# A change to a kernel

A Trainium2 kernel in raw Bass. Each change is traced through the code before it is run; then its result is given, and at the end why.

## The inputs

The reference program's inputs, by name, type and shape:

~~~text
x: float32 [8, 512, 256]
ctx_1024: float32 [8, 512, 256]
mask_1x1xSxS2_bk0: bool [1, 1, 512, 512]
L0_attn_Wq_down: float32 [256, 1024]
L0_attn_Wk_down: float32 [256, 1024]
L0_attn_Wv_down: float32 [256, 1024]
L0_attn_Wq_up_c: float32 [64, 8]
L0_attn_Wq_up_e: float32 [64, 8]
L0_attn_Wk_up_c: float32 [64, 8]
L0_attn_Wk_up_e: float32 [64, 8]
L0_attn_Wv_up: float32 [64, 16]
L0_attn_Wc: float32 [256, 256]
L0_xattn_w_q: float32 [256, 256]
L0_xattn_b_q: float32 [256]
L0_xattn_w_k: float32 [256, 256]
L0_xattn_b_k: float32 [256]
L0_xattn_w_v: float32 [256, 256]
L0_xattn_b_v: float32 [256]
L0_xattn_w_o: float32 [256, 256]
L0_xattn_b_o: float32 [256]
L0_ffn_router_w: float32 [256, 8]
L0_ffn_router_b: float32 [8]
L0_ffn_w1: float32 [8, 256, 1024]
L0_ffn_b1: float32 [8, 1024]
L0_ffn_w2: float32 [8, 1024, 256]
L0_ffn_b2: float32 [8, 256]
~~~

## The kernel

This version passes the check below. Parts that the changes do not touch are left out, as marked.

~~~python
import concourse.bass as bass
from concourse import mybir
from contextlib import ExitStack
F32 = mybir.dt.float32
F32R = mybir.dt.float32r
BF16 = mybir.dt.bfloat16
I32 = mybir.dt.int32
U8 = mybir.dt.uint8
ALU = mybir.AluOpType
ACT = mybir.ActivationFunctionType
AX = mybir.AxisListType
P = 128
B, S, C = 8, 512, 256
H, DH = 16, 16
LAT = 64
TT = S // P
KT = C // P
GROUPS, GH = 4, 4
PAIRS = H // 2
TURNS = 2 * B
NG = TURNS * GROUPS
SPAN = 16 * GROUPS
# ... lines 23 to 28 left out
BIG = float(2 ** 30)
EPS = 1e-5
E_N, DFF, CAP = 8, 1024, 512
NT = B * TT
# ... lines 33 to 36 left out
M_KINDS = ("xt", "qk", "v", "mt", "og", "ot", "y", "xt3", "lg", "bo")
def is_cross(t):
    return t >= B
def turned_by_vector(s):
    return s[0] == "qk" and s[1] == 0 and s[3] == 1
def pooled(s):
    return s[0] == "qk" and (not is_cross(s[1]) or s[2] == 0) and not turned_by_vector(s)
# ... lines 44 to 50 stand in the diff
    at = {}
    def put(u, *step):
        at.setdefault(u, []).append(step)
    for g in range(NG):
        for kt in range(TT):
# ... lines 56 to 60 left out
    for g in range(NG):
# ... lines 62 to 64 left out
        put(16 * g - 7, "shift", g)
        if not is_cross(g // GROUPS):
            for kt in range(TT):
                put(16 * g + 4 * kt + 5, "tri", g, kt)
        put(16 * (g + 1) + 15, "og", g)
# ... lines 70 to 82 stand in the diff
            put(far + (65, 66, 75, 76)[i], "stack", t, i // 2, i % 2)
        put(near + 11, "v", t, 0)
        put(near + 15, "v", t, 1)
        put(own + 50, "resload", t)
        put(after + 3, "ot", t, 0)
# ... lines 88 to 91 left out
        if is_cross(t):
            put(far + (40 if t == B else 20), "split", t)
            put(far - SPAN + 46 if t > B else far + 30, "cload", t)
            put(own + 58, "bias", t)
            put(after + 33, "ln3", t)
            put(after + 45, "table", t)
            put(after + 47, "xt3", t, 0)
            put(after + 51, "xt3", t, 1)
# ... lines 100 to 111 left out
    for u in list(at):
        for s in at[u]:
            if s[0] in M_KINDS and second_reader(s):
                put(u + (0 if s[0] == "xt" and s[1] < 2 else 2), "rest", *s)
    return [s for u in sorted(at) for s in sorted(at[u], key=lambda s: ORDER.get(s[0], len(ORDER)))]
def ordinals(steps, of):
    place = {}
    for s in steps:
        if of(s):
            place[s] = len(place)
    return place
STEPS = program()
M = ordinals(STEPS, lambda s: s[0] in M_KINDS)
BY_M = sorted(M, key=M.get)
HI = ordinals(STEPS, high_first)
FREED = ordinals([s[1:] if s[0] == "rest" else s for s in STEPS if not (s[0] in M_KINDS and second_reader(s))],
                 lambda s: s[0] in M_KINDS and not by_scalar(s))
PO = ordinals(STEPS, pooled)
def attention(nc, x_in, x1, x_out, table, dram, ident, identb, logits):
    ctx = ExitStack()
    with ctx:
        def sb(n, shape, dt):
            return ctx.enter_context(nc.sbuf_tensor(n, shape, dt))
        def sem(n):
            return ctx.enter_context(nc.semaphore(n))
# ... lines 137 to 140 left out
        xin = sb("xin", [P, TT, C], F32)
        xres = sb("xres", [P, TT, C], F32)
        xn = sb("xn", [P, TT, C], F32)
        stats = sb("stats", [P, 2, TT, 6], F32)
        mv = sb("mv", [P, 2, TT, 2], F32)
        lnw = sb("lnw", [P, 2, 4, TT], F32)
# ... lines 147 to 216 left out
        pool_prep = sem("pool_prep")
# ... lines 218 to 227 left out
        pool_chain = sem("pool_chain")
        dve_chain = sem("dve_chain")
        xn_ready = sem("xn_ready")
# ... lines 231 to 234 left out
        m_ready = sem("m_ready")
# ... lines 236 to 246 left out
        pv_done = sem("pv_done")
# ... lines 248 to 277 left out
        def _(sp):
            def xload(t):
                if t > 0:
                    sp.wait_ge(xn_ready, t)
                if is_cross(t):
                    sp.wait_ge(stored, 16 * (t - B + 1))
                sp.dma_start(xin[:, :, :], x_v[t // B][t % B]).then_inc(x_loaded, 16)
# ... lines 285 to 301 left out
            for s in STEPS:
# ... lines 303 to 305 left out
                elif kind == "stack":
                    t, side, r = s[1:]
                    qk = ("qk", t, side, r)
# ... lines 309 to 316 left out
                    elif pooled(qk):
                        sp.wait_ge(q_pool, PO[qk] + 1)
# ... lines 319 to 348 left out
                elif kind == "table":
                    t = s[1]
                    sp.wait_ge(xn3_ready, t - B + 1)
                    sp.dma_start(x_v[3][t - B][:, :, 0:C], xn[:, :, :]).then_inc(rows_stored, 16)
# ... lines 353 to 373 left out
                elif kind == "key":
# ... lines 375 to 377 left out
                    for r in range(2):
                        row = 64 * r + KEY_ROW
                        sp.dma_start(kst[row:row + 1, buf, :, :].bitcast(F32),
                                     key_dram.unsqueeze(1).to_broadcast([1, PAIRS, S])).then_inc(key_row, 16)
# ... lines 382 to 384 left out
        def _(pool):
# ... lines 386 to 389 left out
            nc.gpsimd.memset(tri[:, :], 0.0).then_inc(pool_prep, 1)
            pool.wait_ge(pool_prep, 1)
            nc.gpsimd.affine_select(out=tri[:, S - P:S], in_=tri[:, S - P:S], compare_op=ALU.is_ge, fill=-BIG, base=0,
                                    pattern=[[-1, P]], channel_multiplier=1).then_inc(pool_prep, 1)
            chain = [0]
            def link(ins):
                chain[0] += 1
                ins.then_inc(pool_chain, 1)
                pool.wait_ge(pool_chain, chain[0])
            def deviation(i):
                v, y, a = (lnw[:, i, k, :] for k in range(3))
                link(nc.gpsimd.tensor_scalar(out=v, in0=mv[:, i, :, 1], scalar1=1.0, scalar2=EPS, op0=ALU.mult, op1=ALU.add))
                link(nc.gpsimd.tensor_tensor(out=y, in0=v, in1=half_neg[:, :], op=ALU.pow))
                link(nc.gpsimd.tensor_tensor(out=a, in0=y, in1=y, op=ALU.mult))
                link(nc.gpsimd.tensor_tensor(out=a, in0=a, in1=v, op=ALU.mult))
                link(nc.gpsimd.tensor_scalar(out=a, in0=a, scalar1=-0.5, scalar2=1.5, op0=ALU.mult, op1=ALU.add))
                link(nc.gpsimd.tensor_tensor(out=y, in0=y, in1=a, op=ALU.mult))
            def normalize(x, i, done):
                for t in range(TT):
                    last = nc.gpsimd.tensor_scalar(out=xn[:, t, :], in0=x[:, t, :], scalar1=mv[:, i, t, 0:1],
                                                   scalar2=lnw[:, i, 1, t:t + 1], op0=ALU.subtract, op1=ALU.mult)
                last.then_inc(done, 1)
            def split(hi, lo, src, done):
                link(nc.gpsimd.tensor_scalar(out=hi, in0=src, scalar1=1.0, scalar2=0.0, op0=ALU.mult, op1=ALU.add))
                nc.gpsimd.tensor_tensor(out=lo, in0=src, in1=hi.bitcast(F32), op=ALU.subtract).then_inc(done, 1)
            def run(steps):
                for s in steps:
                    kind = s[0]
# ... lines 418 to 424 stand in the diff
                        if t - 4 >= B:
                            pool.wait_ge(m_ready, M[("xt3", t - 4, 1)] + 1)
                            pool.wait_ge(rows_stored, 16 * (t - 4 - B + 1))
                        normalize(xin, 0, xn_ready)
                    elif kind == "ln3":
# ... lines 430 to 432 left out
                        pool.wait_ge(m_ready, M[("xt", ahead, 1)] + 1)
                        if t > B:
                            pool.wait_ge(m_ready, M[("xt3", t - 1, 1)] + 1)
# ... lines 436 to 441 left out
                    elif kind == "rotate" and pooled(("qk",) + s[1:]):
                        s = ("qk",) + s[1:]
                        t, side, r = s[1:]
                        if is_cross(t):
                            pool.wait_ge(h_done, HI[s] + 1)
                            link(nc.gpsimd.tensor_tensor(out=rope[:, r, :], in0=rope[:, r, :], in1=some_key[:, :], op=ALU.mult))
                        else:
                            evicted(pool, s)
                            src, turn = (rope_of(s)[:, i, :] for i in range(2))
                            link(nc.gpsimd.tensor_tensor(out=turn, in0=turn, in1=sinb, op=ALU.mult))
                            link(nc.gpsimd.tensor_tensor(out=src, in0=src, in1=turn, op=ALU.add))
                    elif kind == "split_qk" and pooled(("qk",) + s[1:]):
# ... lines 454 to 456 left out
                        src = rope[:, r, :] if is_cross(t) else rope_of(("qk",) + s[1:])[:, 0, :]
                        split(qk_h[:, side, r, :], qk_l[:, side, r, :], src, q_pool)
                    elif kind == "tri":
# ... lines 460 to 462 left out
                        nc.gpsimd.affine_select(out=own, in_=own, compare_op=ALU.is_ge, fill=0.0, base=0,
                                                pattern=[[0, GH], [1, P]], channel_multiplier=-1).then_inc(tri_done, 1)
                    elif kind == "split":
                        t = s[1]
                        pool.wait_ge(c_loaded, 16 * (t - B + 1))
                        if t > B:
                            pool.wait_ge(m_ready, M[("v", t - 1, 1)] + 1)
                        split(ct_h[:, :, :], ct_l[:, :, :], craw[:, :, :], ct_split)
                    elif kind == "wsplit":
                        i = s[1]
                        used = (("qk", B - 1, 1, 1), ("v", B - 1, 1), ("y", B - 1, 1))[i]
                        pool.wait_ge(w_raw, (32, 48, 64)[i])
                        pool.wait_ge(m_ready, M[used] + 1)
                        if i == 0:
                            for side in range(2):
                                link(nc.gpsimd.tensor_scalar(out=wqk[:, 0, side, :, :], in0=craw[:, side, :].rearrange("p (a c) -> p a c", a=KT),
                                                             scalar1=1.0, scalar2=0.0, op0=ALU.mult, op1=ALU.add))
                                last = nc.gpsimd.tensor_tensor(out=wqk[:, 1, side, :, :], in0=craw[:, side, :].rearrange("p (a c) -> p a c", a=KT),
                                                               in1=wqk[:, 0, side, :, :].bitcast(F32), op=ALU.subtract)
# ... lines 482 to 495 left out
            nc.gpsimd.memset(vals[:, :, :, :].rearrange("p a b c -> p (a b c)"), 1.0).then_inc(pool_prep, 1)
# ... lines 497 to 500 left out
        def _(pe):
# ... lines 502 to 528 left out
            def run(steps, masked):
                for s in steps:
# ... lines 531 to 535 left out
                    if kind == "pv":
# ... lines 537 to 552 left out
                        if kt == TT - 1 and j == GH - 1:
                            last.then_inc(pv_done, 1)
# ... lines 555 to 595 left out
                    elif kind in ("xt", "xt3"):
                        t, k = s[1:]
                        if kind == "xt":
                            pe.wait_ge(xn_ready, t + 1)
# ... lines 600 to 604 left out
                        for tt in range(TT):
                            if kind == "xt3" and t == TURNS - 1 and k == 0:
                                if tt < TT - 1:
                                    pe.wait_ge(xn3_last, tt + 1)
# ... lines 609 to 631 left out
                    elif kind == "v":
# ... lines 633 to 638 left out
                        for i in range(2):
                            tt = 2 * s[2] + i
# ... lines 641 to 661 left out
                    elif kind == "y":
# ... lines 663 to 668 left out
                        for i in range(2):
                            tt = 2 * s[2] + i
                            last = three(bank[:, i * C:(i + 1) * C], lambda p, k: wo[:, p, k, :], slice(0, C),
                                         ot_h, ot_l, slice(tt * P, (tt + 1) * P), True)
                    if kind in M_KINDS:
                        last.then_inc(m_ready, 1)
# ... lines 675 to 700 left out
            with pe.If(varies == 0):
                run(STEPS[turn:], False)
            with pe.If(varies != 0):
                for s in STEPS[turn:]:
                    run([s], s[0] in ("st", "p1") and is_cross(s[1] // GROUPS))
        @block.scalar
        def _(act):
            def clear(buf):
                for rows, value, done in ((kst, zero, kst_zero), (qst, unit, qst_ones)):
                    for half in range(2):
                        nc.scalar.activation(rows[:, buf, 4 * half:4 * half + 4, :], value[:, :].unsqueeze(2).to_broadcast([P, 4, S]),
# ... lines 712 to 727 left out
            first = STEPS.index(("xt", 0, 1)) + 1
            scores = STEPS.index(("st", 0, 0, 0))
            def step(s):
                kind = s[0]
                if kind == "st":
# ... lines 733 to 735 left out
                    nc.scalar.activation(probs[:, kt, j, 0:n], ps_st[:, i % 2, 0:n], ACT.Exp,
                                         scale=float(DH) ** -0.5).then_inc(exp_done, 1)
                elif kind == "pv" and s[2:] == (TT - 1, GH - 1):
                    g = s[1]
                    act.wait_ge(pv_done, g + 1)
                    if g > 0:
                        act.wait_ge(m_ready, M[("og", g - 1)] + 1)
                    nc.scalar.activation(oraw[:, :], ps_o[:, :], ACT.Copy).then_inc(o_raw, 1)
                elif high_first(s):
                    bank = m_bank(s)
                    act.wait_ge(m_ready, M[s] + 1)
                    if kind == "xt":
# ... lines 748 to 750 left out
                    elif kind == "xt3":
                        t, k = s[1:]
                        if t > B:
                            act.wait_ge(m_ready, M[("lg", t - 1, 1)] + 1)
                        elif k == 0:
                            act.wait_ge(m_ready, M[("bo",)] + 1)
                            act.wait_ge(w_ready, 3)
# ... lines 758 to 764 stand in the diff
                        last.then_inc(h_done, 1)
                    elif kind == "qk" and s[2] == 0:
                        t, side, r = s[1:]
                        act.wait_ge(q_pool, PO[s] - 1)
                        nc.scalar.activation(rope[:, r, :], bank, ACT.Identity, bias=bqk[:, side, r:r + 1]).then_inc(h_done, 1)
                    else:
                        t, side, r = s[1:]
                        act.wait_ge(stacked, 16 * STACK_DMAS * t)
                        nc.scalar.activation(qk_h[:, side, r, :], bank, ACT.Identity, bias=bqk[:, side, r:r + 1]).then_inc(h_done, 1)
            for s in STEPS[:first]:
# ... lines 775 to 780 left out
            for s in STEPS[first:scores]:
# ... lines 782 to 786 left out
            for k in range(KT):
                last = nc.scalar.activation(bv_wide[:, k, :], half_neg[:, 0:1].to_broadcast([P, P]), ACT.Identity, bias=bv[:, k:k + 1], scale=0.0)
            last.then_inc(bv_spread, 1)
            for s in STEPS[scores:]:
                step(s)
        @block.vector
        def _(dve):
            chain = [0]
            def link(ins):
                chain[0] += 1
                ins.then_inc(dve_chain, 1)
                dve.wait_ge(dve_chain, chain[0])
# ... lines 799 to 804 left out
            def run(steps):
                for s in steps:
                    kind = s[0]
                    if kind in ("ln", "ln3"):
                        t = s[1]
                        i = 0 if kind == "ln" else 1
                        src, done = ((xin, stats_ready), (xres, stats3_ready))[i]
                        if kind == "ln":
                            dve.wait_ge(x_loaded, 16 * (t + 1))
                            if t > 0:
                                dve.wait_ge(xn_ready, t)
# ... lines 816 to 819 left out
                        for tt in range(TT):
                            last = nc.vector.bn_stats(stats[:, i, tt, :], src[:, tt, :])
                        link(last)
                        for tt in range(TT):
                            last = nc.vector.bn_aggr(mv[:, i, tt, :], stats[:, i, tt, :])
                        last.then_inc(done, 1)
                        if kind == "ln3" and t == TURNS - 1:
                            dve.wait_ge(last_deviation, 1)
                            for tt in range(TT):
                                nc.vector.tensor_scalar(out=xn[:, tt, :], in0=xres[:, tt, :], scalar1=mv[:, 1, tt, 0:1],
                                                        scalar2=lnw[:, 1, 1, tt:tt + 1], op0=ALU.subtract, op1=ALU.mult
                                                        ).then_inc(xn3_last if tt < TT - 1 else xn3_ready, 1)
                    elif kind == "p1":
# ... lines 833 to 837 left out
                        if i == 0:
                            dve.wait_ge(pool_prep, 3)
                        if n == 0 and g >= 2:
                            dve.wait_ge(m_ready, M[("mt", g - 2)] + 1)
                        bank = ps_p1[:, i % 3, 0:keys]
                        if is_cross(g // GROUPS):
                            nc.vector.tensor_reduce(mx[:, g % 2, at:at + 1], bank, AX.X, ALU.max).then_inc(max_done, 1)
                        else:
# ... lines 846 to 851 stand in the diff
                    elif kind not in M_KINDS or high_first(s):
                        continue
                    bank = m_bank(s)
                    dve.wait_ge(m_ready, M[s] + 1)
                    if high_first(s):
                        dve.wait_ge(h_done, HI[s] + 1)
                    if kind in ("xt", "ot"):
                        hi, lo = (xt_h, xt_l) if kind == "xt" else (ot_h, ot_l)
                        nc.vector.tensor_tensor(out=lo[:, s[2], :], in0=bank, in1=hi[:, s[2], :].bitcast(F32),
                                                op=ALU.subtract).then_inc(m_free, 1)
                    elif kind == "qk":
                        t, side, r = s[1:]
                        if turned_by_vector(s):
# ... lines 865 to 868 left out
                            nc.vector.tensor_tensor(out=a, in0=bank, in1=cosb, op=ALU.mult)
# ... lines 870 to 872 left out
                            link(nc.vector.tensor_tensor(out=b, in0=b, in1=sinb, op=ALU.mult))
                            link(nc.vector.tensor_tensor(out=a, in0=a, in1=b, op=ALU.add))
                            link(nc.vector.tensor_copy(qk_h[:, side, r, :], a))
                            nc.vector.tensor_tensor(out=qk_l[:, side, r, :], in0=a, in1=qk_h[:, side, r, :].bitcast(F32),
                                                    op=ALU.subtract).then_inc(q_vector, 1)
                            dve.wait_ge(q_vector, side + 1)
                        elif not is_cross(t):
# ... lines 880 to 884 left out
                            nc.vector.tensor_tensor(out=a, in0=bank, in1=cosb, op=ALU.mult)
                            nc.vector.stream_shuffle(b, bank, [i ^ 8 for i in range(32)]).then_inc(m_free, 1)
                        else:
                            nc.vector.scalar_tensor_tensor(out=qk_l[:, side, r, :], in0=bank, scalar=bqk[:, side, r:r + 1],
                                                           in1=qk_h[:, side, r, :].bitcast(F32), op0=ALU.add,
# ... lines 890 to 897 stand in the diff
                            out = vals[:, t % 2, 2 * s[2] + i, 0:H * VW].rearrange("p (h e) -> p h e", e=VW)[:, :, 0:DH]
                            src = bank[:, i * C:(i + 1) * C].rearrange("p (h d) -> p h d", h=H)
                            last = nc.vector.tensor_copy(out, src)
                        last.then_inc(m_free, 1)
                    elif kind == "bo":
                        nc.vector.tensor_tensor(out=bo[:, :], in0=bank[:, 0:C], in1=bo[:, :], op=ALU.add).then_inc(m_free, 1)
                    elif kind == "lg":
                        at = (s[1] - B) * TT + 2 * s[2]
                        nc.vector.tensor_tensor(out=logits[:, at:at + 2, :], in0=bank[:, 0:2 * E_N].rearrange("p (t e) -> p t e", e=E_N),
                                                in1=rb[:, :].unsqueeze(1).to_broadcast([P, 2, E_N]), op=ALU.add).then_inc(m_free, 1)
                    elif kind == "mt":
                        if s[1] > 0:
                            dve.wait_ge(shifted, 32 * s[1])
                        nc.vector.tensor_scalar(out=shift[:, :], in0=bank[0:16, 0:P], scalar1=-1.0, scalar2=None,
                                                op0=ALU.mult).then_inc(m_free, 1)
                    elif kind == "og":
# ... lines 914 to 918 left out
                        nc.vector.tensor_tensor(
                            out=ocomp[:, :, (g % GROUPS) * GH * DH:(g % GROUPS + 1) * GH * DH].rearrange("p q (j d) -> p q j d", d=DH),
                            in0=bank.rearrange("p (q j d) -> p q j d", q=TT, d=32)[:, :, :, 0:DH],
                            in1=rec[:, g % 2, :].rearrange("p (q j) -> p q j", q=TT).unsqueeze(3).to_broadcast([P, TT, GH, DH]),
                            op=ALU.mult).then_inc(m_free, 1)
                    elif kind == "y":
                        t = s[1]
                        if is_cross(t):
                            dve.wait_ge(res_bias, t - B + 1)
                        else:
                            dve.wait_ge(xres_loaded, 16 * (t + 1))
# ... lines 930 to 936 stand in the diff
                    last = nc.vector.tensor_tensor(out=head_order(wqk[:, 1, i, ct, :]), in0=head_from(turned[i][:, ct * C:(ct + 1) * C]),
                                                   in1=head_order(wqk[:, 0, i, ct, :]).bitcast(F32), op=ALU.subtract)
                last.then_inc(prep_lo, 1)
            first = STEPS.index(("ln", 0)) + 1
            second = STEPS.index(("rest", "xt", 0, 1)) + 1
            third = STEPS.index(("qk", 0, 1, 1)) + 1
            fourth = STEPS.index(("rest", "xt", 1, 1)) + 1
            nc.vector.memset(ones, 1.0)
            run(STEPS[:first])
            dve.wait_ge(mask_loaded, 16)
            mask_link(nc.vector.tensor_scalar(out=mask_ones, in0=mask_u8, scalar1=1.0, scalar2=None, op0=ALU.mult))
            mask_link(nc.vector.tensor_scalar(out=lower_t[:, :, :], in0=mask_u8, scalar1=BIG, scalar2=-BIG, op0=ALU.mult, op1=ALU.add))
# ... lines 949 to 952 left out
            mask_link(nc.vector.tensor_tensor(out=differs, in0=keepers, in1=keep_all, op=ALU.subtract), False)
            dve.wait_ge(mask_mm, 2)
            mask_link(nc.vector.tensor_reduce(vary_sum, ps_m[:, 1, 0:TT], AX.X, ALU.add))
            nc.vector.tensor_scalar(out=vary[0:1, 0:1], in0=vary_sum[0:1, 0:1], scalar1=0.0, scalar2=None, op0=ALU.is_gt)
            mask_link(nc.vector.tensor_scalar(out=alike, in0=vary_sum, scalar1=0.0, scalar2=None, op0=ALU.is_equal))
            mask_link(nc.vector.tensor_tensor(out=key_cols, in0=keepers.unsqueeze(2).to_broadcast([P, TT, P]),
                                              in1=alike.unsqueeze(2).to_broadcast([P, TT, P]), op=ALU.mult), False)
            low_qk(0)
            low_qk(1)
            run(STEPS[first:second])
# ... lines 963 to 972 stand in the diff
            dve.wait_ge(mask_mm, 3)
            mask_link(nc.vector.tensor_copy(key_mask, ps_o[0:1, :]), False)
            run(STEPS[fourth:])
def mixture(nc, out, table, logits, dram, ident, identb):
    ctx = ExitStack()
    with ctx:
        def sb(n, shape, dt):
            return ctx.enter_context(nc.sbuf_tensor(f"moe_{n}", shape, dt))
        def sem(n):
            return ctx.enter_context(nc.semaphore(f"moe_{n}"))
# ... lines 983 to 997 stand in the diff
        begins = sb("begins", [P, 2, 2], F32)
        need = sb("need", [P, 1], F32)
        up_above = sb("up_above", [P, 2, P], F32)
        up_tied = sb("up_tied", [P, 2, P], F32)
        picked = sb("picked", [P, 2, P], F32)
        rank = sb("rank", [P, 2, P], F32)
        place = sb("place", [P, E_N, NT], I32)
        place_hi = sb("place_hi", [P, E_N, NT], I32)
        place_lo = sb("place_lo", [P, E_N, NT], I32)
        one = sb("one", [P, P], F32)
        before = sb("before", [P, P], BF16)
        own_row = sb("own_row", [P, E_N], BF16)
        same = sb("same", [P, P], BF16)
# ... lines 1011 to 1013 left out
        iota = sb("iota", [P, HI], I32)
        tile_no = sb("tile_no", [P, NT], I32)
        part_no = sb("part_no", [P, 1], F32)
        part_i = sb("part_i", [P, 1], I32)
        hot_hi = sb("hot_hi", [P, 2, NT, HI], BF16)
        hot_lo = sb("hot_lo", [P, 2, NT, LO], BF16)
        hot_id = sb("hot_id", [P, 2, NT, 2, LO], BF16)
# ... lines 1021 to 1023 left out
        ids = sb("ids", [P, E_N, CT], I32)
# ... lines 1025 to 1031 left out
        tok_h = sb("tok_h", [P, 2, KT, CAP], F32R)
        tok_l = sb("tok_l", [P, 2, KT, CAP], F32R)
        relu = sb("relu", [P, 2, CAP], F32)
        hid_h = sb("hid_h", [P, 4, CAP], F32R)
        hid_l = sb("hid_l", [P, 4, CAP], F32R)
# ... lines 1037 to 1039 left out
        ps_h = ctx.enter_context(nc.psum_tensor("moe_ps_h", [P, 2, S], F32))
        ps_y = ctx.enter_context(nc.psum_tensor("moe_ps_y", [P, CT, S], F32))
        in_loaded = sem("in_loaded")
        consts = sem("consts")
        pool_chain = sem("pool_chain")
        dve_chain = sem("dve_chain")
        scores_stored = sem("scores_stored")
        scored = sem("scored")
# ... lines 1048 to 1053 stand in the diff
        begins_ready = sem("begins_ready")
        rank_ready = sem("rank_ready")
        place_turned = sem("place_turned")
        hot_ready = sem("hot_ready")
        id_sum = sem("id_sum")
# ... lines 1059 to 1079 left out
        def hid(buf, e, ft):
            if e == E_N - 1 and ft >= 4:
                term = 0 if buf is hid_h else 1
                return w1[:, (e + 1) % 2, term, (ft - 4) // 2, (ft - 4) % 2 * CAP:((ft - 4) % 2 + 1) * CAP]
# ... lines 1084 to 1086 left out
        def _(sp):
# ... lines 1088 to 1099 left out
            with nc.allow_non_contiguous_dma(reason="8 scores of a row"):
# ... lines 1101 to 1105 left out
        def _(pool):
            n = 0
            for op in (
# ... lines 1109 to 1112 left out
                lambda: nc.gpsimd.iota(iota[:, :], pattern=[[1, HI]], base=0, channel_multiplier=0),
                lambda: nc.gpsimd.iota(tile_no[:, :], pattern=[[1, NT]], base=0, channel_multiplier=0),
                lambda: nc.gpsimd.iota(part_i[:, :], pattern=[[1, 1]], base=0, channel_multiplier=1),
# ... lines 1116 to 1119 left out
            ):
                n += 1
                op().then_inc(pool_chain, 1)
                pool.wait_ge(pool_chain, n)
            pool.sem_inc(consts, 1)
# ... lines 1125 to 1134 left out
            def scatter(e):
                if e > 0:
                    pool.wait_ge(scattered, 16 * CT * e)
                for c in range(CT):
                    pool.wait_ge(weighted, CT * e + (c + 1))
                    nc.gpsimd.indirect_dma_start(out=out[:, :], out_offset=bass.IndirectOffsetOnAxis(ap=ids[:, e, c:c + 1], axis=0),
                                                 in_=part[:, e % 2, c, :], in_offset=None, compute_op=ALU.add).then_inc(scattered, 16)
# ... lines 1142 to 1147 left out
                    gather(e + 2)
                scatter(e)
        @block.tensor
        def _(pe):
            pe.wait_ge(scored, 1)
# ... lines 1153 to 1161 stand in the diff
                nc.tensor.matmul(ps_h[:, 1, 2 * k + 1:2 * k + 2], same[:, :], sums[:, k, 0:1], start=False, stop=(k == 1))
            for h in range(2):
                last = nc.tensor.matmul(ps_h[:, 0, 0:1], same[:, :], sums[:, 0, h:h + 1], start=(h == 0), stop=(h == 1))
            last.then_inc(begins_ready, 1)
            pe.wait_ge(rank_ready, 1)
# ... lines 1167 to 1169 left out
            pe.wait_ge(consts, 1)
            def list_ids(e):
# ... lines 1172 to 1177 left out
                for t in range(NT):
                    last = nc.tensor.matmul(ps_a[0:HI, 0, 0:2 * LO], hot_hi[:, q, t, :], hot_id[:, q, t, :, :].rearrange("p a b -> p (a b)"),
                                            start=(t == 0), stop=(t == NT - 1))
# ... lines 1181 to 1201 left out
            def hidden(e, ft):
# ... lines 1203 to 1207 left out
                for k in range(KT):
                    if ft == 0:
                        pe.wait_ge(t_free, KT * e + k + 1)
                    for wp, xp in ((0, tok_h), (0, tok_l), (1, tok_h)):
                        last = nc.tensor.matmul(ps_h[:, i % 2, :], w1[:, q, wp, k, ft * P:(ft + 1) * P], xp[:, q, k, :],
# ... lines 1213 to 1239 left out
            def keep_busy(n):
                for _ in range(n):
                    nc.tensor.matmul(ps_y[:, CT - 1, :], same[:, :], above[:, :, :].rearrange("p h k -> p (h k)").bitcast(BF16),
# ... lines 1243 to 1266 left out
            pe.wait_ge(w_low, 4 * E_N)
            for ft in range(FT):
                hidden(E_N - 1, ft)
            last_results()
        @block.scalar
# ... lines 1272 to 1277 stand in the diff
                    act.wait_ge(w_loaded[q], 32 * (e // 2 + 1))
                    if e >= 2:
                        act.wait_ge(y_ready, FT * (e - 1))
                if part < 2:
# ... lines 1282 to 1293 left out
            for e in range(E_N):
                for ft in range(FT):
# ... lines 1296 to 1299 left out
                    nc.scalar.activation(relu[:, i % 2, :], ps_h[:, i % 2, :], ACT.Relu, bias=b1[:, e, ft:ft + 1]).then_inc(relu_done, 1)
                    if i >= 4:
                        act.wait_ge(y_ready, min(i - 3, (E_N - 1) * FT))
                    nc.scalar.activation(hid(hid_h, e, ft), ps_h[:, i % 2, :], ACT.Relu, bias=b1[:, e, ft:ft + 1]).then_inc(hid_high, 1)
# ... lines 1304 to 1308 left out
        def _(dve):
            n = [0]
            def link(ins):
                n[0] += 1
                ins.then_inc(dve_chain, 1)
                dve.wait_ge(dve_chain, n[0])
            link(nc.vector.tensor_reduce(top[:, :], logits[:, :, :], AX.X, ALU.max))
            nc.vector.tensor_tensor(out=logits[:, :, :], in0=logits[:, :, :], in1=top[:, :].unsqueeze(2).to_broadcast([P, NT, E_N]),
# ... lines 1317 to 1343 stand in the diff
                        last = nc.vector.tensor_scalar(out=flags[:, h, :], in0=score[:, h, :], scalar1=limit, scalar2=0.0,
                                                       op0=op, op1=ALU.add, accum_out=sums[:, i, h:h + 1])
            dve.wait_ge(consts, 1)
            link(last)
            link(nc.vector.tensor_tensor(out=same_before[:, :], in0=same[:, :], in1=before[:, :], op=ALU.mult))
# ... lines 1349 to 1351 left out
            nc.vector.tensor_scalar(out=need[:, :], in0=ps_h[:, 0, 0:1], scalar1=-1.0, scalar2=float(CAP), op0=ALU.mult, op1=ALU.add)
            link(nc.vector.tensor_copy(begins[:, :, :], ps_h[:, 1, 0:4].rearrange("p (k h) -> p k h", k=2)))
            for i, (up, flags) in enumerate(((up_tied, tied), (up_above, above))):
                for h in range(2):
                    last = nc.vector.tensor_tensor_scan(out=up[:, h, :], data0=one[:, :], data1=flags[:, h, :],
                                                        initial=begins[:, 1 - i, h:h + 1], op0=ALU.mult, op1=ALU.add)
            link(last)
            link(nc.vector.scalar_tensor_tensor(out=picked[:, :, :], in0=up_tied[:, :, :], scalar=need[:, 0:1], in1=tied[:, :, :],
                                                op0=ALU.is_le, op1=ALU.mult))
            nc.vector.scalar_tensor_tensor(out=rank[:, :, :], in0=up_tied[:, :, :], scalar=need[:, 0:1], in1=up_above[:, :, :],
                                           op0=ALU.min, op1=ALU.add)
            link(nc.vector.tensor_tensor(out=picked[:, :, :], in0=picked[:, :, :], in1=above[:, :, :], op=ALU.add))
            nc.vector.tensor_tensor(out=rank[:, :, :], in0=rank[:, :, :], in1=picked[:, :, :], op=ALU.mult).then_inc(rank_ready, 1)
            dve.wait_ge(place_turned, 1)
            def places(some):
                link(nc.vector.tensor_scalar(out=place[:, some, :], in0=ps_a[:, 1, 0:2 * P].rearrange("p (t e) -> p e t", e=E_N)[:, some, :],
                                             scalar1=-1.0, scalar2=None, op0=ALU.add))
                link(nc.vector.tensor_scalar(out=place_hi[:, some, :], in0=place[:, some, :], scalar1=4, scalar2=None, op0=ALU.arith_shift_right))
                link(nc.vector.tensor_scalar(out=place_lo[:, some, :], in0=place[:, some, :], scalar1=LO - 1, scalar2=None, op0=ALU.bitwise_and))
            places(slice(0, 1))
            def one_hots(e):
# ... lines 1373 to 1375 left out
                hi, lo = (v[:, e, :].unsqueeze(2) for v in (place_hi, place_lo))
                nc.vector.tensor_tensor(out=hot_hi[:, q, :, :], in0=hi.to_broadcast([P, NT, HI]),
                                        in1=iota[:, :].unsqueeze(1).to_broadcast([P, NT, HI]), op=ALU.is_equal)
                link(nc.vector.tensor_tensor(out=hot_lo[:, q, :, :], in0=lo.to_broadcast([P, NT, LO]),
                                             in1=iota[:, 0:LO].unsqueeze(1).to_broadcast([P, NT, LO]), op=ALU.is_equal))
                nc.vector.tensor_tensor(out=hot_id[:, q, :, 0, :], in0=hot_lo[:, q, :, :],
                                        in1=tile_no[:, :].unsqueeze(2).to_broadcast([P, NT, LO]), op=ALU.mult)
                nc.vector.tensor_scalar(out=hot_id[:, q, :, 1, :], in0=hot_lo[:, q, :, :], scalar1=part_no[:, 0:1], scalar2=None,
                                        op0=ALU.mult).then_inc(hot_ready, 1)
            def take_ids(e):
# ... lines 1386 to 1388 left out
                nc.vector.scalar_tensor_tensor(out=id_tok[:, q, :], in0=ps_a[0:HI, 0, 0:LO], scalar=float(P), in1=id_part[:, q, :],
                                               op0=ALU.mult, op1=ALU.add).then_inc(id_ready, 1)
            def column_ids(e):
                q = e % 2
                dve.wait_ge(id_spread, e + 1)
                link(nc.vector.tensor_tensor(out=id_wide[:, q, :].rearrange("p (j c) -> p j c", j=4),
                                             in0=ps_a[:, 0, 64:64 + LO].rearrange("p (j c) -> p j c", j=4),
                                             in1=quarter[:, :].unsqueeze(2).to_broadcast([P, 4, 4]), op=ALU.mult))
                with nc.allow_low_precision("one of four is not zero"):
                    nc.vector.tensor_reduce(ids[:, e, :], id_wide[:, q, :].rearrange("p (j c) -> p c j", j=4), AX.X,
                                            ALU.add).then_inc(ids_ready, 1)
            def low_w(e, part):
# ... lines 1401 to 1407 left out
                nc.vector.tensor_tensor(out=out_, in0=raw, in1=hi.bitcast(F32), op=ALU.subtract).then_inc(w_low, 1)
            def low_tokens(e, k):
# ... lines 1410 to 1412 left out
                nc.vector.tensor_tensor(out=tok_l[:, e % 2, k, :], in0=ps_a[:, k, :], in1=tok_h[:, e % 2, k, :].bitcast(F32),
                                        op=ALU.subtract).then_inc(t_free, 1)
# ... lines 1415 to 1438 left out
            for e in range(E_N):
                for ft in range(FT):
# ... lines 1441 to 1443 left out
                    nc.vector.tensor_tensor(out=hid(hid_l, e, ft), in0=relu[:, i % 2, :], in1=hid(hid_h, e, ft).bitcast(F32),
                                            op=ALU.subtract).then_inc(hid_low, 1)
# ... lines 1446 to 1463 left out
                for c in range(CT):
# ... lines 1465 to 1468 left out
                    nc.vector.scalar_tensor_tensor(out=part[:, e % 2, c, :], in0=ps_y[:, c, 0:C], scalar=own[:, e % 2, c:c + 1],
                                                   in1=part[:, e % 2, c, :], op0=ALU.mult, op1=ALU.add).then_inc(weighted, 1)
def layout(inputs):
# ... lines 1472 to 1497 left out
    sign = np.where(np.arange(dim) % 2 == 0, -1.0, 1.0).astype(np.float32)[:, None]
# ... lines 1499 to 1535 left out
~~~

## The check

Each version is built for the chip and then run in the instruction-level simulator with its race detector on. The run must end, and the outputs must be finite and agree with the reference within bounds. A version can fail by a data race, a semaphore race, a deadlock, NaN or inf, wrong values, a read of memory that it has not written, or a refusal by the build. The simulator fills memory that was never written with NaN and refuses most reads of bytes that still belong to an earlier tile.

## Change 1, to the kernel above

~~~diff
--- before.py
+++ after.py
@@ -44,7 +44,7 @@
 def high_first(s):
     return s[0] in ("xt", "ot") or (s[0] == "qk" and is_cross(s[1]) and s[2] == 1) or by_scalar(s)
 def by_scalar(s):
-    return s[0] == "xt3" or (s[0] in ("qk", "v") and is_cross(s[1]) and (s[0] == "v" or s[2] == 0))
+    return s[0] == "xt3" or (s[0] == "v" and (is_cross(s[1]) or s[1] == 0)) or (s[0] == "qk" and is_cross(s[1]) and s[2] == 0)
 def second_reader(s):
     return high_first(s) and not by_scalar(s)
 def program():
@@ -70,13 +70,13 @@
     for t in range(TURNS):
         far, near, own, after = (SPAN * (t + i) for i in (-2, -1, 0, 1))
         put(far - SPAN + 14, "xload", t)
-        put(far - 4 if t == 1 else far + 10, "ln", t)
-        put(far - 4 if t == 1 else far + 13, "norm", t)
-        put(far - 4 if t == 1 else far + 15, "scale", t)
+        put(far - 30 if t == 1 else far + 10, "ln", t)
+        put(far - 28 if t == 1 else far + 13, "norm", t)
+        put(far - 12 if t == 1 else far + 15, "scale", t)
         put(far + (17 if t == 1 else 23), "xt", t, 0)
         put(far + (18 if t == 1 else 27), "xt", t, 1)
         for i in range(4):
-            at_qk = far + ((19, 36, 43, 50) if t == 1 else (35, 43, 51, 59))[i]
+            at_qk = far + ((19, 20, 43, 50) if t == 1 else (35, 43, 51, 59))[i]
             put(at_qk, "qk", t, i // 2, i % 2)
             put(at_qk + 2, "rotate", t, i // 2, i % 2)
             put(at_qk + 4, "split_qk", t, i // 2, i % 2)
@@ -418,7 +418,7 @@
                     if kind == "norm":
                         pool.wait_ge(stats_ready, s[1] + 1)
                         deviation(0)
-                    elif kind == "scale":
+                    elif kind == "scale" and s[1] != 1:
                         t = s[1]
                         if t > 0:
                             pool.wait_ge(m_ready, M[("xt", t - 1, 1)] + 1)
@@ -758,7 +758,10 @@
                         nc.scalar.activation(xnt[:, k, :], bank, ACT.Copy).then_inc(h_done, 1)
                     elif kind == "v":
                         t = s[1]
-                        act.wait_ge(pv_done, GROUPS * (t - 1))
+                        if t == 0:
+                            act.wait_ge(pool_prep, 3)
+                        else:
+                            act.wait_ge(pv_done, GROUPS * (t - 1))
                         for i in range(2):
                             out = vals[:, t % 2, 2 * s[2] + i, 0:H * VW].rearrange("p (h e) -> p h e", e=VW)[:, :, 0:DH]
                             last = nc.scalar.activation(out, bank[:, i * C:(i + 1) * C].rearrange("p (h d) -> p h d", h=H), ACT.Copy)
@@ -846,6 +849,13 @@
                             nc.vector.tensor_tensor_reduce(out=bank, in0=bank, in1=tri[:, S - keys:S], scale=1.0, scalar=-3.0e38,
                                                            op0=ALU.add, op1=ALU.max,
                                                            accum_out=mx[:, g % 2, at:at + 1]).then_inc(max_done, 1)
+                    elif kind == "scale" and s[1] == 1:
+                        dve.wait_ge(pool_chain, 12)
+                        dve.wait_ge(m_ready, M[("xt", 0, 1)] + 1)
+                        for tt in range(TT):
+                            last = nc.vector.tensor_scalar(out=xn[:, tt, :], in0=xin[:, tt, :], scalar1=mv[:, 0, tt, 0:1],
+                                                           scalar2=lnw[:, 0, 1, tt:tt + 1], op0=ALU.subtract, op1=ALU.mult)
+                        last.then_inc(xn_ready, 1)
                     if kind == "rest":
                         s = s[1:]
                         kind = s[0]
@@ -890,8 +900,6 @@
                                                            op1=ALU.subtract).then_inc(m_free, 1)
                     elif kind == "v":
                         t = s[1]
-                        if t == 0:
-                            dve.wait_ge(pool_prep, 3)
                         if t >= 2:
                             dve.wait_ge(pv_done, GROUPS * (t - 1))
                         for i in range(2):
@@ -930,7 +938,6 @@
                         res = xres[:, 2 * s[2]:2 * s[2] + 2, :]
                         nc.vector.tensor_tensor(out=res, in0=bank.rearrange("p (i c) -> p i c", i=2), in1=res,
                                                 op=ALU.add).then_inc(m_free, 1)
-            statistics = [("ln", 1)]
             def low_qk(i):
                 dve.wait_ge(prep_hi, i + 1)
                 for ct in range(KT):
@@ -963,10 +970,9 @@
             dve.wait_ge(prep_hi, 3)
             nc.vector.tensor_tensor(out=wv[:, 1, :, :], in0=turned[2].rearrange("p (a c) -> p a c", a=KT),
                                     in1=wv[:, 0, :, :].bitcast(F32), op=ALU.subtract).then_inc(prep_lo, 1)
-            run(statistics)
             run(STEPS[second:third])
             dve.wait_ge(small_loaded, 80)
-            run([s for s in STEPS[third:fourth] if s not in statistics])
+            run(STEPS[third:fourth])
             dve.wait_ge(prep_hi, 4)
             nc.vector.tensor_tensor(out=wo[:, 1, :, :], in0=wc_raw.rearrange("p (a c) -> p a c", a=KT),
                                     in1=wo[:, 0, :, :].bitcast(F32), op=ALU.subtract).then_inc(prep_lo, 1)
@@ -983,15 +989,24 @@
         FT = DFF // P
         CT = CAP // P
         HI, LO = 32, 16
-        BITS = 30
+        HIGH, LOW, HALF = 8, 7, 0.5
         top = sb("top", [P, NT], F32)
         tot = sb("tot", [P, NT], F32)
         score = sb("score", [P, 2, P], F32)
-        ge = sb("ge", [P, 2, P], BF16)
-        thr = sb("thr", [P, 1], I32)
-        cand = sb("cand", [P, 1], I32)
-        won = sb("won", [P, 1], I32)
-        cnt = sb("cnt", [P, 1], BF16)
+        ge = sb("ge", [P, 2, 2, P], BF16)
+        bits = sb("bits", [P, 2, P], I32)
+        high = sb("high", [P, 2, P], F32)
+        low = sb("low", [P, 2, P], F32)
+        steps = sb("steps", [P, 4], F32)
+        cand = sb("cand", [P, 4], F32)
+        follow = sb("follow", [P, 4], F32)
+        met = sb("met", [P, 3], F32)
+        won = sb("won", [P, 1], F32)
+        cnt = sb("cnt", [P, 2], BF16)
+        cnt_sign = sb("cnt_sign", [P, 1], BF16)
+        sign = sb("sign", [P, 2, P], BF16)
+        same_half = sb("same_half", [P, P], BF16)
+        half_all = sb("half_all", [P, 1], BF16)
         above = sb("above", [P, 2, P], F32)
         tied = sb("tied", [P, 2, P], F32)
         sums = sb("sums", [P, 2, 2], BF16)
@@ -1048,6 +1063,9 @@
         exp_in = sem("exp_in")
         exp_out = sem("exp_out")
         cnt_ready = sem("cnt_ready")
+        cnt_signs = sem("cnt_signs")
+        cand_ready = sem("cand_ready")
+        same_ready = sem("same_ready")
         cnt_sum = sem("cnt_sum")
         score_turned = sem("score_turned")
         sums_ready = sem("sums_ready")
@@ -1153,9 +1171,15 @@
             for h in range(2):
                 last = nc.tensor.transpose(ps_a[:, 0, h * P:(h + 1) * P], logits[:, h * NT // 2:(h + 1) * NT // 2, :].rearrange("p t e -> p (t e)"), ident[:, :])
             last.then_inc(score_turned, 1)
-            for k in range(BITS):
+            pe.wait_ge(same_ready, 1)
+            for k in range(HIGH + LOW):
+                if k > 0:
+                    pe.wait_ge(cand_ready, k + 1)
+                nc.tensor.matmul(ps_h[:, 0, 0:1], same[:, :], half_all[:, :], start=True, stop=False)
+                pe.wait_ge(cnt_signs, k + 1)
+                nc.tensor.matmul(ps_h[:, 0, 0:1], same_half[:, :], cnt_sign[:, :], start=False, stop=True)
                 pe.wait_ge(cnt_ready, k + 1)
-                nc.tensor.matmul(ps_h[:, 0, 0:1], same[:, :], cnt[:, :], start=True, stop=True).then_inc(cnt_sum, 1)
+                nc.tensor.matmul(ps_h[:, 0, 1:3], same[:, :], cnt[:, :], start=True, stop=True).then_inc(cnt_sum, 1)
             pe.wait_ge(sums_ready, 1)
             nc.tensor.matmul(ps_h[:, 1, 0:4], same_before[:, :], sums[:, :, :].rearrange("p k h -> p (k h)"), start=True, stop=False)
             for k in range(2):
@@ -1272,6 +1296,11 @@
         def _(act):
             act.wait_ge(exp_in, 1)
             nc.scalar.activation(logits[:, :, :], logits[:, :, :], ACT.Exp).then_inc(exp_out, 1)
+            for k in range(HIGH + LOW):
+                act.wait_ge(cand_ready, k + 1)
+                with nc.allow_low_precision("sums of 256 signs are even and exact"):
+                    nc.scalar.activation(sign[:, :, :], high[:, :, :] if k < HIGH else score[:, :, :], ACT.Sign, bias=cand[:, 1:2], scale=-1.0,
+                                         accum_out=cnt_sign[:, :]).then_inc(cnt_signs, 1)
             def high_w(e, part):
                 q = e % 2
                 if part == 0:
@@ -1317,27 +1346,64 @@
                                     op=ALU.subtract).then_inc(exp_in, 1)
             with nc.allow_low_precision("zeros and ones"):
                 link(nc.vector.tensor_reduce(own_row[:, :], identb[:, :].rearrange("p (t e) -> p e t", e=E_N), AX.X, ALU.max))
-            nc.vector.tensor_copy(same[:, :].rearrange("p (t e) -> p t e", e=E_N), own_row[:, :].unsqueeze(1).to_broadcast([P, P // E_N, E_N]))
+            link(nc.vector.tensor_copy(same[:, :].rearrange("p (t e) -> p t e", e=E_N), own_row[:, :].unsqueeze(1).to_broadcast([P, P // E_N, E_N])))
+            nc.vector.memset(half_all[:, :], float(NT * P // 2 // (P // E_N)))
+            nc.vector.tensor_scalar(out=same_half[:, :], in0=same[:, :], scalar1=-HALF, scalar2=None, op0=ALU.mult).then_inc(same_ready, 1)
             dve.wait_ge(exp_out, 1)
             link(nc.vector.tensor_reduce(tot[:, :], logits[:, :, :], AX.X, ALU.add))
             link(nc.vector.reciprocal(tot[:, :], tot[:, :]))
             nc.vector.tensor_tensor(out=logits[:, :, :], in0=logits[:, :, :], in1=tot[:, :].unsqueeze(2).to_broadcast([P, NT, E_N]),
                                     op=ALU.mult).then_inc(scored, 1)
-            nc.vector.memset(cand[:, :], 1 << (BITS - 1))
+            dve.wait_ge(consts, 1)
+            link(nc.vector.tensor_copy(steps[:, :], iota[:, 0:4]))
             dve.wait_ge(score_turned, 1)
             link(nc.vector.tensor_copy(score[:, :, :], ps_a[:, 0, 0:2 * P].rearrange("p (h k) -> p h k", h=2)))
-            for k in range(BITS):
-                bit = 1 << (BITS - 1 - k)
+            link(nc.vector.tensor_scalar(out=bits[:, :, :], in0=score[:, :, :].bitcast(I32), scalar1=2 * LOW, scalar2=None,
+                                         op0=ALU.arith_shift_right))
+            link(nc.vector.tensor_copy(high[:, :, :], bits[:, :, :]))
+            def round_of(k, values, left):
                 with nc.allow_low_precision("counts up to 256 are exact"):
-                    nc.vector.tensor_scalar(out=ge[:, :, :], in0=score[:, :, :], scalar1=cand[:, 0:1].bitcast(F32), scalar2=0.0,
-                                            op0=ALU.is_ge, op1=ALU.add, accum_out=cnt[:, :]).then_inc(cnt_ready, 1)
-                link(nc.vector.tensor_scalar(out=thr[:, :], in0=cand[:, :], scalar1=bit, scalar2=bit >> 1,
-                                             op0=ALU.bitwise_xor, op1=ALU.bitwise_or))
+                    for j in range(2):
+                        last = nc.vector.tensor_scalar(out=ge[:, j, :, :], in0=values[:, :, :], scalar1=cand[:, j + 2:j + 3], scalar2=0.0,
+                                                       op0=ALU.is_ge, op1=ALU.add, accum_out=cnt[:, j:j + 1])
+                last.then_inc(cnt_ready, 1)
+                if left > 0:
+                    link(nc.vector.scalar_tensor_tensor(out=follow[:, :], in0=steps[:, :], scalar=float(4 ** (left - 1)),
+                                                        in1=cand[:, 0:1].to_broadcast([P, 4]), op0=ALU.mult, op1=ALU.add))
+                else:
+                    link(nc.vector.tensor_scalar(out=follow[:, :], in0=cand[:, 0:1].to_broadcast([P, 4]), scalar1=HALF, scalar2=None, op0=ALU.add))
                 dve.wait_ge(cnt_sum, k + 1)
-                link(nc.vector.tensor_scalar(out=won[:, :], in0=ps_h[:, 0, 0:1], scalar1=float(CAP), scalar2=float(bit),
-                                             op0=ALU.is_ge, op1=ALU.mult))
-                link(nc.vector.tensor_tensor(out=cand[:, :], in0=thr[:, :], in1=won[:, :], op=ALU.bitwise_or))
-            limit = cand[:, 0:1].bitcast(F32)
+                link(nc.vector.tensor_scalar(out=met[:, :], in0=ps_h[:, 0, 0:3], scalar1=float(CAP), scalar2=0.0,
+                                             op0=ALU.is_ge, op1=ALU.add, accum_out=won[:, :]))
+                return nc.vector.scalar_tensor_tensor(out=cand[:, :], in0=won[:, 0:1].to_broadcast([P, 4]), scalar=float(4 ** left),
+                                                      in1=follow[:, :], op0=ALU.mult, op1=ALU.add)
+            nc.vector.tensor_scalar(out=cand[:, :], in0=steps[:, :], scalar1=float(4 ** (HIGH - 1)), scalar2=-HALF,
+                                    op0=ALU.mult, op1=ALU.add).then_inc(cand_ready, 1)
+            dve.wait_ge(cand_ready, 1)
+            for k in range(HIGH):
+                last = round_of(k, high, HIGH - 1 - k)
+                if k < HIGH - 1:
+                    last.then_inc(cand_ready, 1)
+                    dve.wait_ge(cand_ready, k + 2)
+                else:
+                    link(last)
+            link(nc.vector.tensor_scalar(out=bits[:, :, :], in0=score[:, :, :].bitcast(I32), scalar1=4 ** LOW - 1, scalar2=None,
+                                         op0=ALU.bitwise_and))
+            nc.vector.tensor_copy(low[:, :, :], bits[:, :, :])
+            link(nc.vector.tensor_scalar(out=high[:, :, :], in0=high[:, :, :], scalar1=cand[:, 0:1], scalar2=float(4 ** LOW),
+                                         op0=ALU.subtract, op1=ALU.mult))
+            link(nc.vector.tensor_tensor(out=score[:, :, :], in0=high[:, :, :], in1=low[:, :, :], op=ALU.add))
+            nc.vector.tensor_scalar(out=cand[:, :], in0=steps[:, :], scalar1=float(4 ** (LOW - 1)), scalar2=-HALF,
+                                    op0=ALU.mult, op1=ALU.add).then_inc(cand_ready, 1)
+            dve.wait_ge(cand_ready, HIGH + 1)
+            for k in range(LOW):
+                last = round_of(HIGH + k, score, LOW - 1 - k)
+                if k < LOW - 1:
+                    last.then_inc(cand_ready, 1)
+                    dve.wait_ge(cand_ready, HIGH + k + 2)
+                else:
+                    link(last)
+            limit = cand[:, 0:1]
             with nc.allow_low_precision("counts up to 128 are exact"):
                 for i, (flags, op) in enumerate(((above, ALU.is_gt), (tied, ALU.is_equal))):
                     for h in range(2):
~~~

### Trace

1. Hunks in order.
 - `by_scalar` gains ("v", 0, ·), which alters `high_first`, HI and FREED.
 - In `program()`, ln/norm/scale of turn 1 move to far-30/-28/-12, and qk(1,0,1) moves from far+36 to far+20.
 - Pool skips scale 1.
 - Scalar's "v" branch gains a `pool_prep` wait for t == 0.
 - Vector gains scale 1 (xn, xin, mv, lnw, pool_chain, xn_ready), loses the `pool_prep` wait in "v", and loses `statistics`.
 - `mixture` replaces a 30-step binary search by 8+7 base-4 rounds. New tiles are bits, high, low, steps, follow, met, sign, cnt_sign, same_half and half_all; new semaphores are cnt_signs, cand_ready and same_ready. ps_h bank 0 columns 0:3 are used.

2. Positions for turn 1: far = 64·(1-2) = -64, so ln is at -94, norm at -92, scale at -76, xt at -47/-46, qk at -45, -44, -21, -14. Turn 0 has far = -128: ln -118, norm -115, scale -113, xt -105/-101, qk -93, -85, -77, -69. The xload of turn 1 is at -114 and waits `xn_ready` 1.

3. Vector slices: `second` ends at rest xt(0,1), u = -101; `third` ends at qk(0,1,1), u = -69. Both ln 1 (-94) and scale 1 (-76) fall in `STEPS[second:third]`, so each runs once and removing `statistics` drops nothing. After the new `elif`, "scale" reaches `elif kind not in M_KINDS ...: continue`, so no bank is touched.

4. Does `dve.wait_ge(pool_chain, 12)` name the end of norm 1? `deviation` has six links: norm 0 gives 1..6 and norm 1 gives 7..12. The first pooled rotation is qk(0,0,0) at -93+2 = -91, after -92. Splits and wsplit come later still. Twelve is therefore the last write of `y`, which is the lnw row read by scale 1. Pool awaits each link, so the counter rises in order.

5. Hazards of xn and mv. Pool's normalize of turn 0 reads mv; ln 1 waits `xn_ready` 1 before writing it. The xn overwrite waits `m_ready` for xt(0,1), so the PE reads of turn 0 are done. The mv written by Vector is ordered through stats_ready, Pool, and pool_chain. `xn_ready` becomes 2 from Vector; Pool's increment to 3 waits m_ready of xt(1,1), which needs 2. No two increments compete for one wait.

6. Cycle check: norm 1 on Pool needs ln 1 (-94); Vector's scale 1 needs norm 1 and xt(0,1). Pool's rotation at -91 follows norm 1, and Vector does not need that rotation before -76 in the printed lines. No cycle appears.

7. v(0) on Scalar: Pool increments pool_prep three times, the third by the `vals` memset, and Scalar waits 3 before writing vals[0]. The Vector write of v(1) at u = 11 follows the p1 wait `dve.wait_ge(pool_prep, 3)`. HI follows STEPS order, which is Scalar's order; FREED excludes `by_scalar`. The PE waits before pv and before bank reuse are left out.

8. qk(1,0,1) now gives Pool the order rotate 00 (-43), rotate 01 (-42), split 00 (-41), split 01 (-40). Could both share one rope buffer? `rope_of(s)` takes the step, but its body and Vector's waits before the eviction (lines 880-884) are left out. One buffer guarded by a wait for the previous split would lock up; the printed lines cannot settle this, so it remains the residual risk.

9. Mixture constants: NT = 32, and an expert has 16 partitions × 256 scores = 4096. Softmax bits are at most 0x3F800000, 30 bits; `>> 14` leaves 16 bits, eight base-4 digits; the remaining 14 bits make seven. Integers of 16 bits are exact in fp32, and so are the halves.

10. Round 0: cand = [-0.5, 16383.5, 32767.5, 49151.5]. Sign(cand1 - high) is never zero, and its sum is 256 - 2·ge, even and within ±256, hence exact in bf16. `same_half` contributes ge - 128 per partition, total ge - 2048. `half_all` = 4096/2/16 = 128, summed over 16 partitions is +2048. Column 0 holds ge exactly; columns 1:3 hold the other two counts.

11. Does the third matmul's `start=True` in the same bank damage column 0? The Trainium skill's PSUM page says a first matmul clears the written bits of the bank, not the data. Column 0 is already complete and nothing accumulates there until the next round's `start=True`. The numbers stand.

12. Digit update: won is 0..3, the count of satisfied candidates; cand = won·4^left + cand0 + i·4^(left-1). At left = 0 follow is cand0 + 0.5, giving an integer base. Then score = (high - cand0)·16384 + low: difference 0 gives 0..16383, difference 1 at least 16384, difference -1 at most -1, all exact. Larger magnitudes round but stay outside the searched range. The final is_gt and is_equal against cand0 are consistent.

13. Semaphores: cand_ready is 1 initially, 2..8 after rounds 0..6, 9 = HIGH+1 at the low start, then 10..15. PE and Scalar wait k+1, up to 15. PE's wait for k > 0 follows Vector's linked read of ps_h, so no bank conflict. At k = 8 both wait 9, after `score` is rewritten and linked.

14. Scalar against Vector: cand, high and score are overwritten only after cnt_sum k+1, which PE issues after cnt_signs k+1. cnt_sign is rewritten only after cand_ready k+1, after PE consumed it. cnt and ge follow the same wait. For k = 7 to 8 the `high` rewrite follows cnt_sum 8. Closed by `dve.wait_ge(cnt_sum, k + 1)`.

15. First reads: steps comes from iota after `dve.wait_ge(consts, 1)`, and Pool's constants do not depend on the search. half_all and same_half precede same_ready; `same` is now linked. low is not linked, but the next linked op on the in-order Vector queue covers it. bf16 accumulators sit inside allow_low_precision; won is F32. Shift and mask are on I32 in and out.

16. SBUF grows by about 4.4 KiB a partition in `mixture` (3 KiB for bits, high and low); the total cannot be formed. Scalar's weight work now starts after 15 rounds; none of the search waits on it.

17. No printed line gives a fault. The riskiest new access is the Vector write of xn at scale 1, closed by `dve.wait_ge(pool_chain, 12)` with the m_ready wait. The remaining doubt is a lock-up over rope buffers or over a hidden prologue order. The forecast is a pass.

Verdict before the run: it passes the check (chance of passing: 76 in 100).

### Result

The version passed the check.

## Why change 1 passed

A near version failed with a data race:

~~~text
RaceCondition: Single-core race (core 0)
WRITE(moe_ge) without proper synchronization with prior op WRITE(moe_ge) which is DVE instruction #2190, but this WRITE is only synchronized with DVE instructions through #2189.
Prior Instruction I-25833 : DVE TensorScalarPtr wait:S[moe_cand_ready]>=1 out=[dt.bfloat16@moe_ge_set:[[256, 128], [1, 256]], dt.bfloat16@moe_cnt_set:[[2, 128], [1, 1]]] in=[dt.float32@moe_high_set:[[256, 128], [1, 256]], dt.float32@moe_cand_set+2:[[4, 128], [1, 1]], 0] op0=AluOpType.is_ge reverse0=False op1=AluOpType.add reverse1=False apply_transpose=False is_tensor_scalar_addr=False is_scalar_tensor_tensor=False is_tensor_tensor_scan=False negate_second_output=False 
[cut]
~~~

From that version to this one:

~~~diff
--- before.py
+++ after.py
@@ -994,5 +994,5 @@
         tot = sb("tot", [P, NT], F32)
         score = sb("score", [P, 2, P], F32)
-        ge = sb("ge", [P, 2, P], BF16)
+        ge = sb("ge", [P, 2, 2, P], BF16)
         bits = sb("bits", [P, 2, P], I32)
         high = sb("high", [P, 2, P], F32)
@@ -1365,5 +1365,5 @@
                 with nc.allow_low_precision("counts up to 256 are exact"):
                     for j in range(2):
-                        last = nc.vector.tensor_scalar(out=ge[:, :, :], in0=values[:, :, :], scalar1=cand[:, j + 2:j + 3], scalar2=0.0,
+                        last = nc.vector.tensor_scalar(out=ge[:, j, :, :], in0=values[:, :, :], scalar1=cand[:, j + 2:j + 3], scalar2=0.0,
                                                        op0=ALU.is_ge, op1=ALU.add, accum_out=cnt[:, j:j + 1])
                 last.then_inc(cnt_ready, 1)
~~~

Each round of the new search makes two passes: `for j in range(2)` issues two Vector `tensor_scalar` instructions with no wait between them, and only `last.then_inc(cnt_ready, 1)` signals. Both must store a full comparison result, although only `accum_out` is used later. The line that keeps them apart is `out=ge[:, j, :, :]`, with `ge` allocated as `[P, 2, 2, P]`; `cnt[:, j:j + 1]` likewise gives each pass its own column.

The near version wrote `ge[:, :, :]` in both passes. Its message names DVE instruction #2190, which waits `S[moe_cand_ready]>=1` and reads `moe_cand_set+2`, so it is j = 0 of the first round. The second write of `moe_ge`, very likely j = 1, was synchronized only through #2189. The rule comes from the message: queue order on the Vector engine does not order two writes of the same bytes. The Vector page says the same of read-after-write.

Between rounds, `dve.wait_ge(cnt_sum, k + 1)` orders the reuse, since PE reaches that count only after `cnt_ready`. The kernel before the change wrote `ge` once a round, with linked steps before the next. No printed line reads `ge`, so harm on a chip from the near version looks unlikely; not run.

The trace in hindsight. The forecast was right, and steps 9 to 14 carried it: the counts, the digits and `cand_ready` up to 15 recount correctly. Step 14's "cnt and ge follow the same wait" covers reuse between rounds only; the two `ge` writes inside one round, where the near version broke, were never examined. Step 17 named the `xn` write as riskiest instead.

The pass settles step 8's lock-up doubt over the rope buffers and step 16's space doubt. Steps 4 and 7 also rested on left-out lines: Pool's other links and slices, and the place of the first p1.

To carry over. When one instruction is turned into an unlinked loop on the same engine, check every output of each pass, including a result nobody reads, for bytes shared with the other pass. On the Vector engine, separate slices, a wait or an explicit drain must keep the writes apart.
